# A change to a kernel

A Trainium2 kernel in raw Bass. Each change is traced through the code before it is run; then its result is given, and at the end why.

## The inputs

The reference program's inputs, by name, type and shape:

~~~text
x: float32 [4, 512, 256]
ctx_1024: float32 [4, 64, 256]
L0_attn_lambdas: float32 [6, 1, 1, 256]
L0_attn_k_A: float32 [256, 64]
L0_attn_k_B: float32 [64, 256]
L0_attn_g_A: float32 [256, 128]
L0_attn_g_B: float32 [128, 256]
L0_attn_w_A: float32 [256, 64]
L0_attn_w_B: float32 [64, 256]
L0_attn_w_miu: float32 [1, 1, 256]
L0_attn_a_A: float32 [256, 64]
L0_attn_a_B: float32 [64, 256]
L0_attn_a_time: float32 [1, 1, 256]
L0_attn_x_A: float32 [256, 192]
L0_attn_x_B: float32 [6, 32, 256]
L0_attn_x_miu: float32 [1, 1, 256]
L0_attn_x_time: float32 [4, 64]
L0_attn_gn_gamma: float32 [256]
L0_attn_gn_beta: float32 [256]
L0_attn_rW: float32 [256, 256]
L0_attn_kW: float32 [256, 256]
L0_attn_vW: float32 [256, 256]
L0_attn_oW: float32 [256, 256]
L0_xattn_Wq: float32 [16, 256, 16]
L0_xattn_bq: float32 [16, 16]
L0_xattn_Wk: float32 [16, 256, 16]
L0_xattn_bk: float32 [16, 16]
L0_xattn_Wv: float32 [16, 256, 16]
L0_xattn_bv: float32 [16, 16]
L0_xattn_Wo: float32 [256, 256]
L0_xattn_bo: float32 [256]
L0_ffn_Wg: float32 [256, 8]
L0_ffn_bg: float32 [8]
L0_ffn_W1: float32 [8, 256, 1024]
L0_ffn_W2: float32 [8, 256, 1024]
L0_ffn_W3: float32 [8, 1024, 256]
L1_attn_in_proj_w: float32 [4, 256, 1024]
L1_attn_conv_w: float32 [4, 512, 4]
L1_attn_conv_b: float32 [4, 512]
L1_attn_x_proj_w: float32 [4, 512, 48]
L1_attn_dt_proj_w: float32 [4, 16, 512]
L1_attn_dt_proj_b: float32 [4, 512]
L1_attn_A_log: float32 [4, 512, 16]
L1_attn_D: float32 [4, 512]
L1_attn_out_proj_w: float32 [4, 512, 256]
L1_attn_ln_w: float32 [4, 256]
L1_attn_ln_b: float32 [4, 256]
L1_xattn_fm_w: float32 [16, 16]
L1_xattn_fm_b: float32 [16]
L1_xattn_fc_w: float32 [256, 512]
L1_xattn_fc_b: float32 [256]
L1_ffn_ln1_g: float32 [256]
L1_ffn_ln1_b: float32 [256]
L1_ffn_w1: float32 [1024, 256]
L1_ffn_b1: float32 [1024]
L1_ffn_ln2_g: float32 [1024]
L1_ffn_ln2_b: float32 [1024]
L1_ffn_w2: float32 [256, 1024]
L1_ffn_b2: float32 [256]
~~~

## The kernel

This version passes the check below. Parts that the changes do not touch are left out, as marked.

~~~python
from contextlib import ExitStack
import numpy as np
import concourse.bass as bass
from concourse import mybir
F32 = mybir.dt.float32
BF16 = mybir.dt.bfloat16
U32 = mybir.dt.uint32
I32 = mybir.dt.int32
ALU = mybir.AluOpType
ACT = mybir.ActivationFunctionType
AX = mybir.AxisListType
ds, ts = bass.ds, bass.ts
P = 128
B, T, D = 4, 512, 256
TOK = B * T
NT = TOK // P
TPB = T // P
# ... lines 18 to 20 left out
    def __init__(self, sem, names, before=0):
        self.sem, self.names, self.next, self.before = sem, names.split(), 0, before
# ... lines 23 to 27 left out
    def at(self, name, turn=0):
        return self.sem, (turn + self.before) * len(self.names) + self.names.index(name) + 2
# ... lines 30 to 34 left out
    def sb(name, shape, dt=F32):
        return ctx.enter_context(nc.sbuf_tensor(name, shape, dt))
# ... lines 37 to 44 left out
def begin(eng, *steps):
    for s in steps:
        eng.sem_inc(s.sem, 1 + s.before * len(s.names))
# ... lines 48 to 52 left out
    sb, pb, sem = memory(nc, ctx)
# ... lines 54 to 72 left out
    sb, pb, sem = memory(nc, ctx)
# ... lines 74 to 82 left out
    at = np.arange(width)
# ... lines 84 to 133 left out
LN_VECTOR, LN_SCALAR = "lnstats lnmean lneps lnrstd lnout", "lnsqrt"
# ... lines 135 to 138 left out
        self.sd, self.rstd = sb(f"{name}_sd", [P, n]), sb(f"{name}_rstd", [P, n])
# ... lines 140 to 178 left out
        sb, pb, sem = memory(nc, ctx)
# ... lines 180 to 206 left out
        signal = lambda name, steps: Steps(sem(f"rf_{name}"), steps, 2)
# ... lines 208 to 487 left out
def rwkv_scan(nc, g, m):
# ... lines 489 to 492 left out
    with ExitStack() as ctx:
        sb, pb, sem = memory(nc, ctx)
# ... lines 495 to 520 left out
        signal = lambda name, steps: Steps(sem(f"rs_{name}"), steps, 1)
        each = lambda name: " ".join(f"{name}{h}" for h in heads) + " "
# ... lines 523 to 541 left out
        with nc.Block() as block:
# ... lines 543 to 605 left out
            def _(v):
                begin(v, dve, dvf, dvs)
                stt = nc.vector.scalar_tensor_tensor
# ... lines 609 to 799 left out
def rwkv_output(nc, g, m):
    with ExitStack() as ctx:
        sb, pb, sem = memory(nc, ctx)
# ... lines 803 to 811 left out
        signal = lambda name, steps: Steps(sem(f"ro_{name}"), steps, 1)
# ... lines 813 to 815 left out
        with nc.Block() as block:
# ... lines 817 to 881 left out
            def _(t):
                begin(t, pe)
                t.wait_ge(weights_in, 48)
                with t.Fori(0, B) as b:
# ... lines 886 to 891 left out
                    t.wait_ge(*dve_o.at("res", b - 1))
# ... lines 893 to 897 left out
def cross_attention(nc, g, m):
    UN = TPB * DC
    NPAIR = HC // 2
    NE = 4
    LAG = 3
    with ExitStack() as ctx:
        sb, pb, sem = memory(nc, ctx)
# ... lines 905 to 926 left out
        signal = lambda name, steps: Steps(sem(f"ca_{name}"), steps, 1)
# ... lines 928 to 933 left out
        with nc.Block() as block:
# ... lines 935 to 967 left out
            def _(a):
                begin(a, act_h, act_u, act_t)
                def copy_x(b):
# ... lines 971 to 974 left out
                    nc.scalar.activation(cT[:, :, :], bank[2][:, 0:D].rearrange("p (c n) -> p c n", c=DC), ACT.Copy).then_inc(*act_h("xT"))
                def projected(b):
                    a.wait_ge(*pe_u.at(f"sc{UN - 1}", b - 1))
# ... lines 978 to 983 left out
                def body(b, tail=True, following=True):
                    def at(u):
                        a.wait_ge(*pe_u.at(f"at{u}", b))
                        tl, c = u // DC, u % DC
                        nc.scalar.activation(aT[:, c, :, tl * P:(tl + 1) * P], bank[6 + u % 2][:, :].rearrange("p (j n) -> p j n", j=NPAIR), ACT.Copy).then_inc(*act_u(f"at{u}"))
                    for u in us:
                        a.wait_ge(*dve_u.at(f"sb{u}", b))
                        nc.scalar.activation(E[:, u % NE, :, :], E[:, u % NE, :, :], ACT.Exp, scale=K2 ** -0.5).then_inc(*act_u(f"ex{u}"))
# ... lines 992 to 1014 left out
            def _(v):
# ... lines 1016 to 1018 left out
                def head(b):
                    v.wait_ge(*pe_u.at(f"sc{UN - 1}", b - 1))
# ... lines 1021 to 1031 left out
                def finish(b):
# ... lines 1033 to 1036 left out
                    i.then_inc(*dve_t("res"))
# ... lines 1038 to 1070 left out
            def _(t):
# ... lines 1072 to 1088 left out
                def body(b, following=True):
                    def at(u):
                        t.wait_ge(*pool_u.at(f"nm{u}", b))
                        if u == 0:
                            t.wait_ge(*dve_t.at("res", b - 1))
                        if u >= 2:
                            t.wait_ge(*act_u.at(f"at{u - 2}", b))
                        for j in range(NPAIR):
                            i = nc.tensor.transpose(bank[6 + u % 2][:, j * P:(j + 1) * P], A[:, u % NE, 2 * j:2 * j + 2, :].rearrange("p h s -> p (h s)"), m.ident[:, :])
                        i.then_inc(*pe_u(f"at{u}"))
                    t.wait_ge(*dve_h.at("kbd", b))
                    for u in us:
                        tl, c = u // DC, u % DC
# ... lines 1102 to 1115 left out
                    t.wait_ge(*act_u.at(f"at{UN - 1}", b))
# ... lines 1117 to 1138 left out
    sb, pb, sem = memory(nc, ctx)
# ... lines 1140 to 1149 left out
def moe_route(nc, g, m):
    with ExitStack() as ctx:
        sb, pb, sem = memory(nc, ctx)
# ... lines 1153 to 1163 left out
        before, seq = sb("mr_before", [P, E8, NT]), sb("mr_seq", [P, NT, E8])
# ... lines 1165 to 1173 left out
        pe2 = Steps(sem("mr_tensor2"), "seq")
        act2 = Steps(sem("mr_scalar2"), "exp")
        dve2 = Steps(sem("mr_vector2"), "top topi topf hot label tot scan before seq pick pos over cap slot1 slot2 slot "
                     "idx diff one w1 w2")
        with nc.Block() as block:
# ... lines 1179 to 1196 left out
            def _(a):
# ... lines 1198 to 1205 left out
                nc.scalar.activation(m.route_w[:, 1, :], m.route_w[:, 1, :], ACT.Exp).then_inc(*act2("exp"))
            @block.tensor
            def _(t):
# ... lines 1209 to 1223 left out
                nc.tensor.matmul(bank[1][:, 0:P], m.ones[:, :], label[:, :, :].rearrange("p t e -> p (t e)"), start=True, stop=True).then_inc(*pe2("seq"))
            @block.vector
            def _(v):
# ... lines 1227 to 1229 left out
                tt, tsc = nc.vector.tensor_tensor, nc.vector.tensor_scalar
# ... lines 1231 to 1253 left out
                v.wait_ge(*pe2.at("seq"))
# ... lines 1255 to 1270 left out
                tsc(full(over), full(pos), float(CAP), None, ALU.is_gt).then_inc(*dve2("over"))
                last()
                tsc(full(slot), topf[:, :, 0:2].rearrange("p t k -> p k t"), float(CAP), -1.0, ALU.mult, ALU.add).then_inc(*dve2("cap"))
# ... lines 1274 to 1276 left out
                tsc(full(pos), full(slot), -1.0, float(SLOTS), ALU.mult, ALU.add).then_inc(*dve2("slot2"))
# ... lines 1278 to 1282 left out
                v.wait_ge(*act2.at("exp"))
                tsc(m.route_w[:, 0, :], m.route_w[:, 1, :], 1.0, None, ALU.add).then_inc(*dve2("one"))
# ... lines 1285 to 1288 left out
def moe_experts(nc, g, m):
    NE, FC = NE5, FC5
    disp, outs, W12, W3, w_in = m.rows_in, m.rows_out, m.W12, m.W3, m.w_in
    TURNS = E8 // NE
    with ExitStack() as ctx:
        sb, pb, sem = memory(nc, ctx)
# ... lines 1295 to 1312 left out
        dve2 = Steps(sem("me_vector2"), "y1 y2 " + LN_VECTOR)
        act2 = Steps(sem("me_scalar2"), LN_SCALAR)
        idx = lambda k, i: bass.IndirectOffsetOnAxis(ap=m.slot[:, k, i:i + 1], axis=0)
        with nc.Block() as block:
# ... lines 1317 to 1342 left out
            def _(a):
# ... lines 1344 to 1352 left out
                for n in ns:
# ... lines 1354 to 1367 left out
                    nc.scalar.activation(buf[0:CT[2][1], 2, :], bank[7][0:CT[2][1], 0:D], ACT.Copy).then_inc(*act("o"))
# ... lines 1369 to 1375 left out
            def _(v):
# ... lines 1377 to 1383 left out
                stt = nc.vector.scalar_tensor_tensor
# ... lines 1385 to 1427 left out
        sb, pb, sem = memory(nc, ctx)
# ... lines 1429 to 1435 left out
MC = DI // P
SPLIT = 8
SU, CU = DSTATE // SPLIT, 2
NBUF, NBC = 4, 3
def mamba(nc, g, m):
    TURNS = NL6 * B
    UN = SPLIT * MC // CU
    us = range(UN)
    assert MC == B
    with ExitStack() as ctx:
        sb, pb, sem = memory(nc, ctx)
# ... lines 1447 to 1477 left out
        each = lambda *names: " ".join(f"{n}{c}" for c in ms for n in names)
        per = lambda *names: " ".join(f"{n}{k}{c}" for k in us for c in "ab" for n in names)
        signal = lambda name, steps, before=2: Steps(sem(f"mb_{name}"), steps, before)
# ... lines 1481 to 1488 left out
        dve2, act2 = Steps(sem("mb_vector2"), "res " + LN_VECTOR), Steps(sem("mb_scalar2"), LN_SCALAR)
# ... lines 1490 to 1506 left out
        with nc.Block() as block:
            @block.sync
            def _(sp):
# ... lines 1510 to 1522 left out
                def load_bc(k, it):
                    e = k % HALF
                    src = scratch[it:it + 1, :, :].rearrange("o (x n) t -> (o x) n t", x=2)[:, SU * e:SU * (e + 1), :].partition_broadcast(P)
                    sp.dma_start(full(buffer(k, it)), src).then_inc(bc_in[(UN * it + k) % NBC], 16)
# ... lines 1527 to 1540 left out
                for it in range(TURNS):
                    j, l = it + 1, layer(it)
                    more, ending = j < TURNS, l + 1 < NL6
# ... lines 1544 to 1570 left out
                sp.wait_ge(*acs.at(f"dA{UN - 1}b", TURNS - 1))
# ... lines 1572 to 1633 left out
            def _(a):
                av = nc.scalar.activation
                begin(a, acf, acs, acd, act_, act2)
                def stage_x(j):
                    a.wait_ge(*pot.at("lb", j - B))
                    a.wait_ge(*ppf.at("xT", j - 1))
                    av(full(xs), tiles(j), ACT.Copy).then_inc(*acf("xs"))
# ... lines 1641 to 1645 left out
                def copy_u(j, c):
# ... lines 1647 to 1649 left out
                    av(upad[:, c, DCONV - 1:], bank[c % 2][:, :], ACT.Copy).then_inc(*acf(f"u{c}"))
                def silu_u(j, c):
# ... lines 1652 to 1655 left out
                    av(u[:, j % 2, c, :], bank[c % 2][:, :], ACT.Silu, bias=colj(j, c, CB)).then_inc(*acf(f"v{c}"))
                def silu_z(j, c):
                    a.wait_ge(*(dvg.at("gate1", j - 2) if c >= CU else dvg.at("gate0", j - 1)))
                    a.wait_ge(*ppf.at(f"z{c}", j))
                    av(sz(j, c), bank[c % 2][:, :], ACT.Silu).then_inc(*acf(f"z{c}"))
                def copy_pr(j):
                    a.wait_ge(*ppf.at("pr", j))
                    a.wait_ge(bc_out, 16 * j)
                    av(pr[:, :], bank[0][0:DTR + 2 * DSTATE, :], ACT.Copy).then_inc(*acf("pr"))
                def softplus1(j, cs):
                    if cs[0] == 0:
                        a.wait_ge(*acs.at(f"dA{UN - 1}b", j - 2))
                        a.wait_ge(*pof.at("du", j - 2))
                    for c in cs:
                        a.wait_ge(*ppf.at(f"d{c}", j))
                        av(z[:, c, :], bank[1 - c % 2][:, :], ACT.Abs, bias=colj(j, c, DTB))
                        av(delta[:, j % 2, c, :], bank[1 - c % 2][:, :], ACT.Relu, bias=colj(j, c, DTB)).then_inc(*acf(f"d{c}"))
                def softplus2(j):
                    a.wait_ge(*acf.at("d3", j))
                    av(z, z, ACT.Exp, scale=-1.0).then_inc(*acf("ze"))
                    a.wait_ge(*acf.at("ze", j))
                    a.wait_ge(*pof.at("dl", j - 1))
                    av(full(lnv), z, ACT.Ln, bias=1.0).then_inc(*acf("ln"))
                    a.wait_ge(*acf.at("ln", j))
                    av(full(lnv), full(lnv), ACT.Relu, bias=shift[:, 0:1]).then_inc(*acf("mx"))
                def softplus3(j):
                    a.wait_ge(*dvf.at("zs", j))
                    a.wait_ge(*acd.at("du1b", j - 1))
                    av(full(poly), z, ACT.Square, scale=3.0 ** -0.5, bias=shift[:, 1:2]).then_inc(*acf("sh"))
                    a.wait_ge(*acf.at("sh", j))
                    av(full(poly), full(poly), ACT.Identity, bias=shift[:, 3:4]).then_inc(*acf("sq"))
                def inputs(it, half):
                    kb, tb = before(half * HALF, it, 1)
                    a.wait_ge(*pof.at("du", it))
                    for c, part in enumerate("ab"):
                        a.wait_ge(*dvs.at(f"bx{kb}{part}", tb))
                        av(du[c][:, :], poly[:, half * CU + c, :], ACT.Copy).then_inc(*acd(f"du{half}{part}"))
                def root(turn):
                    a.wait_ge(*dvt.at("lnmean", turn))
                    av(ln.sd[:, :], ln.mv[:, :, 1], ACT.Sqrt, bias=shift[:, 2:3]).then_inc(*act_("lnsqrt"))
                a.wait_ge(all_in, 32)
                av(full(A), full(A), ACT.Exp).then_inc(prepared, 1)
                a.wait_ge(prepared, 3)
                a.wait_ge(*ppf.at("xT", -1))
                av(full(xs), tiles(0), ACT.Copy).then_inc(staged, 1)
# ... lines 1701 to 1712 left out
                for it in range(TURNS):
                    j = it + 1
                    more = j < TURNS
# ... lines 1716 to 1755 left out
            def _(v):
                tt, stt, tsc = nc.vector.tensor_tensor, nc.vector.scalar_tensor_tensor, nc.vector.tensor_scalar
# ... lines 1758 to 1764 left out
                tsc(full(A), full(A), -1.0, None, ALU.mult).then_inc(prepared, 1)
                v.wait_ge(prepared, 3)
                def clip(j):
                    v.wait_ge(*acf.at("ln", j))
                    tsc(z, z, SMALL, None, ALU.min).then_inc(*dvf("zs"))
# ... lines 1770 to 1776 left out
                def residual(turn):
# ... lines 1778 to 1782 left out
                    i.then_inc(*dvt("res"))
                    v.wait_ge(*dvt.at("res", turn))
# ... lines 1785 to 1792 left out
                def inverse(turn):
                    v.wait_ge(*act_.at("lnsqrt", turn))
                    nc.vector.reciprocal(ln.rstd[:, :], ln.sd[:, :]).then_inc(*dvt("lnrstd"))
                clip(0)
                for it in range(TURNS):
                    j = it + 1
                    more = j < TURNS
# ... lines 1800 to 1830 left out
                tt(m.x[:, :, :].rearrange("p t d -> p (t d)"), m.x[:, :, :].rearrange("p t d -> p (t d)"),
                   delta[:, :, :, :].rearrange("p a c t -> p (a c t)"), ALU.add).then_inc(*dve2("res"))
# ... lines 1833 to 1835 left out
            def _(t):
                mm = nc.tensor.matmul
                begin(t, ppf, pps, ppt)
                def x_part(j):
# ... lines 1840 to 1845 left out
                    if j > 2:
                        t.wait_ge(*dvt.at("res", j - 3))
# ... lines 1848 to 1892 left out
                for it in range(TURNS):
                    j = it + 1
                    more = j < TURNS
# ... lines 1896 to 1927 left out
                t.wait_ge(*dvt.at("res", TURNS - 2))
                out(TURNS - 1, acf.at("z3", TURNS - 1))
def feature_attention(nc, g, m):
    UN = TPB * DC
    NPAIR = HC // 2
    NE = 4
    LAG = 3
    FO = 2 * D // P
    with ExitStack() as ctx:
        sb, pb, sem = memory(nc, ctx)
# ... lines 1938 to 1957 left out
        us = range(UN)
        signal = lambda name, steps: Steps(sem(f"fa_{name}"), steps, 2)
        lagging = lambda now, late: " ".join(f"{now}{u}" + (f" {late}{u - LAG}" if u >= LAG else "") for u in us) + "".join(f" {late}{u}" for u in us[-LAG:])
        pe_h, pe_u, pe_t = signal("tensor_h", "xT z"), signal("tensor_u", lagging("sc", "at")), signal("tensor_t", "o fc")
        dve_h, dve_t = signal("vector_h", "vz kbd vbd"), signal("vector_t", "res fcb " + LN_VECTOR)
        dve_u = signal("vector_u", " ".join(f"mx{u} sb{u}" + (f" sm{u - 1} rc{u - 1}" if u else "") for u in us) + f" sm{UN - 1} rc{UN - 1}")
        act_h, act_u, act_t = signal("scalar_h", "xT qk vf"), signal("scalar_u", lagging("ex", "at")), signal("scalar_t", "o " + LN_SCALAR)
        pool_u = signal("pool_u", " ".join(f"nm{u}" for u in us))
        with nc.Block() as block:
# ... lines 1967 to 1978 left out
            def _(po):
                begin(po, pool_u)
                for b in range(B):
                    for u in us:
                        ub, tb = (u - NE, b) if u >= NE else (u - NE + UN, b - 1)
# ... lines 1984 to 1988 left out
            def _(a):
                av = nc.scalar.activation
                begin(a, act_h, act_u, act_t, m.ws_a)
                def copy_x(j):
                    a.wait_ge(*pe_h.at("z", j - 1))
                    a.wait_ge(*pe_h.at("xT", j))
                    for c in range(DC):
                        av(xT[:, c, :], bank[c][:, :], ACT.Copy)
                    av(cT[:, :, :], bank[2][:, 0:D].rearrange("p (c n) -> p c n", c=DC), ACT.Copy).then_inc(*act_h("xT"))
                def projected(j):
                    a.wait_ge(*pe_u.at(f"sc{UN - 1}", j - 2))
                    a.wait_ge(*dve_h.at("kbd", j - 2))
                    a.wait_ge(*pe_h.at("z", j))
                    for sign, (scale, bias) in enumerate(((1.0, fb), (-1.0, nfb))):
                        for c in range(DC):
                            av(kf[:, j % 2, c, sign, :], bank[2][:, c * SK:(c + 1) * SK], ACT.Exp, bias=bias[:, 0:1], scale=scale)
                            i = av(qf[:, j % 2, c, sign, :], bank[c][:, :], ACT.Exp, bias=bias[:, 0:1], scale=scale)
# ... lines 2006 to 2008 left out
                    for sign, scale in enumerate((1.0, -1.0)):
                        i = av(vf[:, sign, :], vz[:, :], ACT.Exp, scale=scale)
                    i.then_inc(*act_h("vf"))
                def values_out(b):
                    a.wait_ge(*pe_t.at("fc", b - 1))
                    a.wait_ge(*pe_t.at("o", b))
                    for c in range(FO):
                        i = av(oT[:, c, :], bank[c][:, :], ACT.Copy)
# ... lines 2017 to 2021 left out
                for b in range(B):
                    more = b + 1 < B
                    def at(u):
                        if u == 0:
                            a.wait_ge(*pe_t.at("o", b - 2))
                        a.wait_ge(*pe_u.at(f"at{u}", b))
                        tl, c = u // DC, u % DC
                        av(aT[:, b % 2, c, :, tl * P:(tl + 1) * P], bank[6 + u % 2][:, :].rearrange("p (j n) -> p j n", j=NPAIR), ACT.Copy).then_inc(*act_u(f"at{u}"))
                    for u in us:
                        a.wait_ge(*dve_u.at(f"sb{u}", b))
                        av(E[:, u % NE, :, :], E[:, u % NE, :, :], ACT.Exp, scale=D ** -0.5).then_inc(*act_u(f"ex{u}"))
                        if u >= LAG:
                            at(u - LAG)
                        if more and u == 0:
                            copy_x(b + 1)
                        if b > 1 and u == 1:
# ... lines 2038 to 2044 stand in the diff
                    if b == 1:
                        weight_casts(nc, a, m)
                ln_scalar(nc, a, dve_t, act_t, B - 2, ln)
                values_out(B - 1)
                ln_scalar(nc, a, dve_t, act_t, B - 1, ln)
            @block.vector
            def _(v):
                begin(v, dve_h, dve_u, dve_t, m.ws)
# ... lines 2053 to 2061 left out
                def key_blocks(j):
                    v.wait_ge(*pe_u.at(f"sc{UN - 1}", j - 2))
# ... lines 2064 to 2076 left out
                def residual(b):
# ... lines 2078 to 2081 left out
                    i.then_inc(*dve_t("res"))
                def finish(b):
                    v.wait_ge(*dve_t.at("res", b))
# ... lines 2085 to 2092 left out
                for b in range(B):
                    more = b + 1 < B
# ... lines 2095 to 2101 left out
                    for u in us:
# ... lines 2103 to 2106 left out
                        ub, tb = (u - NE, b) if u >= NE else (u - NE + UN, b - 1)
# ... lines 2108 to 2113 left out
                        if more and u == 3:
                            values(b + 1)
                        if more and u == 5:
                            key_blocks(b + 1)
                        if more and u == 6:
# ... lines 2119 to 2121 left out
                    sums(UN - 1)
# ... lines 2123 to 2130 left out
            def _(t):
                begin(t, pe_h, pe_u, pe_t, m.ws_p)
                flat = lambda ap: ap.rearrange("p h s -> p (h s)")
                def transposes(j):
                    t.wait_ge(*act_h.at("qk", j - 1))
                    t.wait_ge(*dve_h.at("vz", j - 1))
                    if j > 2:
                        t.wait_ge(*dve_t.at("res", j - 3))
# ... lines 2139 to 2151 left out
                def values_out(b):
                    t.wait_ge(*act_u.at(f"at{UN - 1}", b))
                    t.wait_ge(*dve_h.at("vbd", b))
                    t.wait_ge(*dve_t.at("res", b - 1))
# ... lines 2156 to 2164 left out
                def output(b, part):
                    if part == 0:
                        t.wait_ge(*act_t.at("o", b))
                    for q in (0, 1) if part == 0 else (2, 3):
                        i = product(nc, bank[q // 2][:, (q % 2) * D:(q % 2 + 1) * D], [(oT[:, c, q * P:(q + 1) * P], fcT[:, c, :]) for c in range(FO)])
                    if part:
                        i.then_inc(*pe_t("fc"))
# ... lines 2172 to 2176 left out
                for b in range(B):
                    more = b + 1 < B
                    def at(u):
                        t.wait_ge(*pool_u.at(f"nm{u}", b))
                        t.wait_ge(*(act_u.at(f"at{u - 2}", b) if u >= 2 else act_u.at(f"at{UN - 2 + u}", b - 1)))
                        for j in range(NPAIR):
                            i = nc.tensor.transpose(bank[6 + u % 2][:, j * P:(j + 1) * P], flat(A[:, u % NE, 2 * j:2 * j + 2, :]), m.ident[:, :])
                        i.then_inc(*pe_u(f"at{u}"))
                    t.wait_ge(*dve_h.at("kbd", b))
                    for u in us:
                        tl, c = u // DC, u % DC
                        t.wait_ge(*(dve_u.at(f"sb{u - 2}", b) if u >= 2 else dve_u.at(f"sb{UN - 2 + u}", b - 1)))
                        product(nc, bank[4 + u % 2][:, :], [(qf[:, b % 2, c, sign, tl * P:(tl + 1) * P], flat(Kbd[b % 2][:, c, sign, :, :])) for sign in range(2)]).then_inc(*pe_u(f"sc{u}"))
                        if u >= LAG:
                            at(u - LAG)
                        if more and u == 0:
# ... lines 2193 to 2209 stand in the diff
ROUND = 1.5 * 2.0 ** 23
HF, FC2 = 1024, 1024 // P
def tail_memory(nc, ctx, m):
    sb, pb, sem = memory(nc, ctx)
    m.w1, m.w2 = sb("qf_w1", [P, DC, HF]), sb("qf_w2", [P, FC2, D])
    m.wq1, m.wq2 = sb("qf_wq1", [P, DC, HF], BF16), sb("qf_wq2", [P, FC2, D], BF16)
    m.wsum, m.wmean, m.wscale = sb("qf_wsum", [P, 2]), sb("qf_wmean", [P, 2]), sb("qf_wscale", [P, 2])
    m.round = sb("qf_round", [P, 2])
    m.w_in = sem("qf_w_in")
    m.ws = Steps(sem("qf_weights_vector"), "sum mean clip rec r1 r2 l1 l2")
    m.ws_a, m.ws_p = Steps(sem("qf_weights_scalar"), "q1 q2"), Steps(sem("qf_weights_tensor"), "sum")
# ... lines 2221 to 2231 left out
def weight_mean(nc, v, m, total):
    v.wait_ge(*m.ws_p.at("sum"))
    nc.vector.tensor_scalar(m.wmean[:, :], total, 1.0 / (D * HF), None, ALU.mult).then_inc(*m.ws("mean"))
def weight_rounding(nc, v, m):
    tsc = nc.vector.tensor_scalar
    nc.vector.memset(m.round[:, 0:1], -ROUND)
    nc.vector.memset(m.round[:, 1:2], ROUND)
    v.wait_ge(*m.ws.at("mean"))
    tsc(m.wmean[:, :], m.wmean[:, :], 1e-5, None, ALU.max).then_inc(*m.ws("clip"))
    v.wait_ge(*m.ws.at("clip"))
    nc.vector.reciprocal(m.wscale[:, :], m.wmean[:, :]).then_inc(*m.ws("rec"))
    v.wait_ge(*m.ws.at("rec"))
    for k, w in enumerate((m.w1, m.w2)):
        tsc(full(w), full(w), m.wscale[:, k:k + 1], 1.0, ALU.mult, ALU.min).then_inc(*m.ws(f"r{k + 1}"))
    for k, w in enumerate((m.w1, m.w2)):
        v.wait_ge(*m.ws.at(f"r{k + 1}"))
        tsc(full(w), full(w), -1.0, ROUND, ALU.max, ALU.add).then_inc(*m.ws(f"l{k + 1}"))
def weight_casts(nc, a, m):
    for k, w, wq in ((1, m.w1, m.wq1), (2, m.w2, m.wq2)):
        a.wait_ge(*m.ws.at(f"l{k}"))
        nc.scalar.activation(full(wq), full(w), ACT.Identity, bias=m.round[:, 0:1]).then_inc(*m.ws_a(f"q{k}"))
def quantised_ffn(nc, g, m):
    with ExitStack() as ctx:
        sb, pb, sem = memory(nc, ctx)
        identb = sb("qf_identb", [P, P], BF16)
        rows = {n: sb(f"qf_{n}", [P, w]) for n, w in (("g1", D), ("b1n", D), ("b1", HF), ("g2", HF), ("b2n", HF), ("b2", D))}
        h1 = sb("qf_h1", [P, TPB, D])
        h1q = sb("qf_h1q", [P, TPB, D], BF16)
        h1T = sb("qf_h1T", [P, DC, T], BF16)
        h2 = sb("qf_h2", [P, 2, TPB, HF])
        h2q = sb("qf_h2q", [P, TPB, HF], BF16)
        h2T = sb("qf_h2T", [P, TPB, FC2, P], BF16)
        q1, q2 = ({n: sb(f"qf_{n}{k}", [P, TPB]) for n in ("max", "scale", "inv")} for k in (1, 2))
        lna, lnc = ln_buffers(sb, "qf_lna", TPB), ln_buffers(sb, "qf_lnc", TPB)
        stats, mv, sd, rstd = (sb(f"qf_{n}", s) for n, s in (("stats", [P, TPB, 2, 6]), ("mv", [P, TPB, 2]), ("sd", [P, TPB]), ("rstd", [P, TPB])))
        bank = [pb(f"qf_p{i}", [P, 512]) for i in range(4)]
        obank = [pb(f"qf_o{i}", [P, 512]) for i in range(2)]
        tbank = [pb(f"qf_t{i}", [P, 1024], BF16) for i in range(2)]
        norm_in, rows_in, x_out, ident_made = (sem(f"qf_{n}") for n in ("norm_in", "rows_in", "x_out", "ident_made"))
        tl = range(TPB)
        each = lambda *names: " ".join(f"{n}{q}" for q in tl for n in names)
# ... lines 2273 to 2280 stand in the diff
        dve2 = signal("vector_2", "rstd " + groups("g", "n") + " max clip rec inv")
        dve3 = signal("vector_3", "res b2 stats mean eps rstd out")
        row = lambda n, w: rows[n][:, :].rearrange("p (o n) -> p o n", o=1).broadcast_to([P, TPB, w])
        def tile(b, q):
            return m.x[:, TPB * b + q, :]
        def tiles(b):
            return m.x[:, TPB * b:TPB * b + TPB, :]
        with nc.Block() as block:
            @block.sync
            def _(sp):
# ... lines 2291 to 2293 left out
                vectors(norm_in, (("g1", "ln1_g"), ("b1n", "ln1_b")))
                vectors(rows_in, (("b1", "b1"), ("g2", "ln2_g"), ("b2n", "ln2_b"), ("b2", "b2")))
                for b in range(B):
                    sp.wait_ge(*dve3.at("out", b))
                    sp.dma_start(g["out"][b].rearrange("(t p) d -> p t d", p=P), tiles(b)).then_inc(x_out, 16)
                sp.wait_ge(x_out, 16 * B)
# ... lines 2300 to 2309 stand in the diff
                    av(full(h1q), full(h1), ACT.Identity, bias=m.round[:, 0:1]).then_inc(*act1("q"))
                    a.wait_ge(*pe1.at("h1T", j))
                    a.wait_ge(*pe1.at(f"h{TPB - 1}", j - 1))
                    av(h1T[:, :, :].rearrange("p c t -> p (c t)"), tbank[0][:, :], ACT.Copy).then_inc(*act1("h1T"))
                def gelu(j):
                    for q in tl:
                        a.wait_ge(*dve_e.at(f"e{q}", j))
                        av(h2[:, j % 2, q, :], h2[:, j % 2, q, :], ACT.Gelu).then_inc(*act1(f"g{q}"))
# ... lines 2318 to 2351 stand in the diff
                begin(v, dve_s, dve1, dve_e, dve_st, dve2, dve3)
                tt, stt, tsc = nc.vector.tensor_tensor, nc.vector.scalar_tensor_tensor, nc.vector.tensor_scalar
                def first_stats(j):
                    v.wait_ge(*dve1.at(f"g{TPB - 1}", j - 1))
                    for q in tl:
                        i = nc.vector.bn_stats(lna.stats[:, q, :], tile(j, q))
                    i.then_inc(*dve_s("stats"))
                    v.wait_ge(*dve_s.at("stats", j))
                    for q in tl:
                        i = nc.vector.bn_aggr(lna.mv[:, q, :], lna.stats[:, q, :])
                    i.then_inc(*dve_s("mean"))
                    v.wait_ge(*dve_s.at("mean", j))
                    tsc(lna.sd[:, :], lna.mv[:, :, 1], LN_EPS, None, ALU.add).then_inc(*dve_s("eps"))
                def affine(dve, j, src, h, mean, inverse, gain, offset):
                    v.wait_ge(*dve.at("rstd", j))
                    for q in tl:
                        stt(h(q), src(q), mean[:, q, 0:1], gain, ALU.subtract, ALU.mult).then_inc(*dve(f"g{q}"))
                    for q in tl:
                        v.wait_ge(*dve.at(f"g{q}", j))
                        stt(h(q), h(q), inverse[:, q:q + 1], offset, ALU.mult, ALU.add).then_inc(*dve(f"n{q}"))
                def largest(dve, j, h, sc):
                    v.wait_ge(*dve.at(f"n{TPB - 1}", j))
                    nc.vector.tensor_reduce(sc["max"][:, :], h, AX.X, ALU.max, apply_absolute_value=True).then_inc(*dve("max"))
                    v.wait_ge(*dve.at("max", j))
                    tsc(sc["max"][:, :], sc["max"][:, :], 1e-5, 1.0 / 127.0, ALU.max, ALU.mult).then_inc(*dve("clip"))
# ... lines 2377 to 2383 stand in the diff
                    largest(dve1, j, full(h1), q1)
                    v.wait_ge(*dve1.at("rec", j))
                    for q in tl:
                        tsc(h1[:, q, :], h1[:, q, :], q1["scale"][:, q:q + 1], ROUND, ALU.mult, ALU.add).then_inc(*dve1(f"low{q}"))
                    v.wait_ge(*dve_e.at(f"e{TPB - 1}", j - 1))
                    tsc(q1["inv"][:, :], q1["max"][:, :], m.wmean[:, 0:1], None, ALU.mult).then_inc(*dve1("inv"))
                def first_products(j):
                    v.wait_ge(*dve1.at("inv", j))
                    for q in tl:
                        v.wait_ge(*pe1.at(f"h{q}", j))
                        v.wait_ge(*act3.at(f"q{q}", j - 2))
                        for half in range(2):
                            cols = slice(half * 512, half * 512 + 512)
                            i = stt(h2[:, j % 2, q, cols], bank[2 * (q % 2) + half][:, :], q1["inv"][:, q:q + 1], rows["b1"][:, cols], ALU.mult, ALU.add)
                        i.then_inc(*dve_e(f"e{q}"))
                def second_stats(b):
                    v.wait_ge(*dve2.at(f"g{TPB - 1}", b - 1))
                    for q in tl:
                        v.wait_ge(*act1.at(f"g{q}", b))
                        for half in range(2):
                            i = nc.vector.bn_stats(stats[:, q, half, :], h2[:, b % 2, q, half * 512:half * 512 + 512])
                    i.then_inc(*dve_st("stats"))
                    v.wait_ge(*dve_st.at("stats", b))
                    for q in tl:
                        i = nc.vector.bn_aggr(mv[:, q, :], stats[:, q, :, :])
                    i.then_inc(*dve_st("mean"))
                    v.wait_ge(*dve_st.at("mean", b))
                    tsc(sd[:, :], mv[:, :, 1], LN_EPS, None, ALU.add).then_inc(*dve_st("eps"))
                def second_norm(b):
                    v.wait_ge(*act2.at("sqrt", b))
                    nc.vector.reciprocal(rstd[:, :], sd[:, :]).then_inc(*dve2("rstd"))
# ... lines 2415 to 2424 stand in the diff
                    for q in tl:
                        i = stt(tile(b, q), obank[q // 2][:, (q % 2) * D:(q % 2 + 1) * D], q2["inv"][:, q:q + 1], tile(b, q), ALU.mult, ALU.add)
                    i.then_inc(*dve3("res"))
                    v.wait_ge(*dve3.at("res", b))
                    tt(tiles(b), tiles(b), row("b2", D), ALU.add).then_inc(*dve3("b2"))
                    v.wait_ge(*dve3.at("b2", b))
                    v.wait_ge(*dve3.at("out", b - 1))
                    for q in tl:
                        i = nc.vector.bn_stats(lnc.stats[:, q, :], tile(b, q))
                    i.then_inc(*dve3("stats"))
                    v.wait_ge(*dve3.at("stats", b))
                    for q in tl:
                        i = nc.vector.bn_aggr(lnc.mv[:, q, :], lnc.stats[:, q, :])
                    i.then_inc(*dve3("mean"))
                    v.wait_ge(*dve3.at("mean", b))
                    tsc(lnc.sd[:, :], lnc.mv[:, :, 1], LN_EPS, None, ALU.add).then_inc(*dve3("eps"))
                def last_norm(b):
                    v.wait_ge(*act4.at("sqrt", b))
                    nc.vector.reciprocal(lnc.rstd[:, :], lnc.sd[:, :]).then_inc(*dve3("rstd"))
                    v.wait_ge(*dve3.at("rstd", b))
                    for q in tl:
                        i = tsc(tile(b, q), tile(b, q), lnc.mv[:, q, 0:1], lnc.rstd[:, q:q + 1], ALU.subtract, ALU.mult)
                    i.then_inc(*dve3("out"))
                nc.vector.tensor_copy(identb[:, :], m.ident[:, :]).then_inc(ident_made, 1)
                first_stats(0)
                v.wait_ge(norm_in, 32)
                first_quantised(0)
# ... lines 2452 to 2470 stand in the diff
            def _(t):
                begin(t, pe1, pe2)
# ... lines 2473 to 2479 stand in the diff
                    i.then_inc(*pe1("h1T"))
                def first_product(j, q):
                    if q == 0:
                        t.wait_ge(*act1.at("h1T", j))
                    t.wait_ge(*(dve_e.at(f"e{q - 2}", j) if q >= 2 else dve_e.at(f"e{q + TPB - 2}", j - 1)))
                    for half in range(2):
                        i = product(nc, bank[2 * (q % 2) + half][:, :], [(h1T[:, c, q * P:(q + 1) * P], m.wq1[:, c, half * 512:half * 512 + 512]) for c in range(DC)])
                    i.then_inc(*pe1(f"h{q}"))
# ... lines 2488 to 2499 stand in the diff
                t.wait_ge(*m.ws_a.at("q2"))
                for b in range(-1, B):
                    if b + 1 < B:
                        transposes(b + 1)
                        for q in tl:
                            first_product(b + 1, q)
                    if b >= 0:
                        second_transposes(b, 0)
                        for q in tl:
# ... lines 2509 to 2536 left out
~~~

## The check

Each version is built for the chip and then run in the instruction-level simulator with its race detector on. The run must end, and the outputs must be finite and agree with the reference within bounds. A version can fail by a data race, a semaphore race, a deadlock, NaN or inf, wrong values, a read of memory that it has not written, or a refusal by the build. The simulator fills memory that was never written with NaN and refuses most reads of bytes that still belong to an earlier tile. The race detector takes semaphore waits and drains, with what follows from them, as order. Queue order serves between TensorE's matmuls and transposes, except in the row-tile case below; on another engine it does not order a compute instruction's write after an earlier compute instruction's read, whatever the distance. It also counts as data races, when nothing orders them, two engines on one PSUM bank and 32-partition quadrant, reads included; two matmuls from different row tiles of one tiling mode into one bank and quadrant; and two Pool instructions in which different Q7 cores both read or both write the same 16 partitions, the cores being counted from each operand's start partition. A wait on an engine's compute instruction covers its earlier compute instructions. Most reads of SBUF or PSUM bytes last written under another tensor's name are refused, padding included.

## Change 1, to the kernel above

~~~diff
--- before.py
+++ after.py
@@ -2038,7 +2038,7 @@
                             ln_scalar(nc, a, dve_t, act_t, b - 2, ln)
                         if more and u == 3:
                             projected(b + 1)
-                        if b and u == 5:
+                        if b and u == 6:
                             values_out(b - 1)
                     for u in us[-LAG:]:
                         at(u)
@@ -2193,17 +2193,17 @@
                             transposes(b + 1)
                         if more and u == 2:
                             projections(b + 1)
-                        if b and u == 4:
+                        if b and u == 5:
                             values_out(b - 1)
-                        if b and u == 6:
+                        if b and u == 7:
                             output(b - 1, 0)
-                        if b and u == 7:
-                            output(b - 1, 1)
                         if b == 0 and u == 5:
                             t.wait_ge(*dve_h.at("vz", 1))
                             weight_total(nc, t, m, bank[3][:, 256:258])
                     for u in us[-LAG:]:
                         at(u)
+                        if b and u == UN - LAG:
+                            output(b - 1, 1)
                 values_out(B - 1)
                 output(B - 1, 0)
                 output(B - 1, 1)
@@ -2273,8 +2273,9 @@
         groups = lambda *names: " ".join(f"{n}{q}" for n in names for q in tl)
         signal = lambda name, steps: Steps(sem(f"qf_{name}"), steps, 2)
         pe1, pe2 = signal("tensor_1", "h1T " + each("h")), signal("tensor_2", "h2T0 " + " ".join(f"h2T{q + 1} o{q}" for q in tl[:-1]) + f" o{TPB - 1}")
-        act1, act2 = signal("scalar_1", "sqrt q h1T " + each("g")), signal("scalar_2", "sqrt")
-        act3, act4 = signal("scalar_3", each("r") + " " + each("q") + " " + each("h2T")), signal("scalar_4", "sqrt")
+        act0, act1, act2 = signal("scalar_0", "sqrt"), signal("scalar_1", "q h1T " + each("g")), signal("scalar_2", "sqrt")
+        actr, act3, act4 = signal("scaled", each("r")), signal("scalar_3", each("q")), signal("scalar_4", "sqrt")
+        acth = signal("copies", each("h2T"))
         dve_s = signal("vector_stats1", "stats mean eps")
         dve1 = signal("vector_1", "rstd " + groups("g", "n") + " max clip rec " + each("low") + " inv")
         dve_e, dve_st = signal("vector_e", each("e")), signal("vector_stats2", "stats mean eps")
@@ -2300,10 +2301,10 @@
             @block.scalar
             def _(a):
                 av = nc.scalar.activation
-                begin(a, act1, act2, act3, act4)
+                begin(a, act0, act1, act2, actr, act3, act4, acth)
                 def first_sqrt(j):
                     a.wait_ge(*dve_s.at("eps", j))
-                    av(lna.sd[:, :], lna.sd[:, :], ACT.Sqrt).then_inc(*act1("sqrt"))
+                    av(lna.sd[:, :], lna.sd[:, :], ACT.Sqrt).then_inc(*act0("sqrt"))
                 def first_half(j):
                     a.wait_ge(*dve1.at(f"low{TPB - 1}", j))
                     a.wait_ge(*pe1.at("h1T", j - 1))
@@ -2318,34 +2319,41 @@
                 def second_sqrt(b):
                     a.wait_ge(*dve_st.at("eps", b))
                     av(sd[:, :], sd[:, :], ACT.Sqrt).then_inc(*act2("sqrt"))
-                def second_half(b):
+                def scaled(b):
                     a.wait_ge(*dve2.at("rec", b))
                     for q in tl:
-                        av(h2[:, b % 2, q, :], h2[:, b % 2, q, :], ACT.Identity, scale=q2["scale"][:, q:q + 1], bias=m.round[:, 1:2]).then_inc(*act3(f"r{q}"))
+                        av(h2[:, b % 2, q, :], h2[:, b % 2, q, :], ACT.Identity, scale=q2["scale"][:, q:q + 1], bias=m.round[:, 1:2]).then_inc(*actr(f"r{q}"))
+                def cast(b):
                     for q in tl:
-                        a.wait_ge(*act3.at(f"r{q}", b))
+                        a.wait_ge(*actr.at(f"r{q}", b))
                         a.wait_ge(*pe2.at(f"h2T{q}", b - 1))
                         av(h2q[:, q, :], h2[:, b % 2, q, :], ACT.Identity, bias=m.round[:, 0:1]).then_inc(*act3(f"q{q}"))
+                def copies(b):
                     for q in tl:
                         a.wait_ge(*pe2.at(f"h2T{q}", b))
                         a.wait_ge(*pe2.at(f"o{q}", b - 1))
-                        av(h2T[:, q, :, :].rearrange("p c t -> p (c t)"), tbank[q % 2][:, :], ACT.Copy).then_inc(*act3(f"h2T{q}"))
+                        av(h2T[:, q, :, :].rearrange("p c t -> p (c t)"), tbank[q % 2][:, :], ACT.Copy).then_inc(*acth(f"h2T{q}"))
                 def last_sqrt(b):
                     a.wait_ge(*dve3.at("eps", b))
                     av(lnc.sd[:, :], lnc.sd[:, :], ACT.Sqrt).then_inc(*act4("sqrt"))
                 first_sqrt(0)
                 first_half(0)
                 gelu(0)
+                second_sqrt(0)
                 for b in range(B):
-                    if b + 1 < B:
+                    more = b + 1 < B
+                    if more:
                         first_sqrt(b + 1)
-                    second_sqrt(b)
+                        first_half(b + 1)
                     if b:
                         last_sqrt(b - 1)
-                    if b + 1 < B:
-                        first_half(b + 1)
+                    if more:
                         gelu(b + 1)
-                    second_half(b)
+                        scaled(b)
+                        second_sqrt(b + 1)
+                    cast(b)
+                    if more:
+                        copies(b)
                 last_sqrt(B - 1)
             @block.vector
             def _(v):
@@ -2377,7 +2385,7 @@
                     v.wait_ge(*dve.at("clip", j))
                     nc.vector.reciprocal(sc["scale"][:, :], sc["max"][:, :]).then_inc(*dve("rec"))
                 def first_quantised(j):
-                    v.wait_ge(*act1.at("sqrt", j))
+                    v.wait_ge(*act0.at("sqrt", j))
                     nc.vector.reciprocal(lna.rstd[:, :], lna.sd[:, :]).then_inc(*dve1("rstd"))
                     v.wait_ge(*act1.at("q", j - 1))
                     affine(dve1, j, lambda q: tile(j, q), lambda q: h1[:, q, :], lna.mv, lna.rstd, rows["g1"][:, :], rows["b1n"][:, :])
@@ -2415,10 +2423,21 @@
                     h = lambda q: h2[:, b % 2, q, :]
                     affine(dve2, b, h, h, mv, rstd, rows["g2"][:, :], rows["b2n"][:, :])
                 def second_largest(b):
-                    v.wait_ge(*act3.at(f"r{TPB - 1}", b - 1))
+                    v.wait_ge(*actr.at(f"r{TPB - 1}", b - 1))
                     largest(dve2, b, h2[:, b % 2, :, :], q2)
                     v.wait_ge(*dve3.at("res", b - 1))
                     tsc(q2["inv"][:, :], q2["max"][:, :], m.wmean[:, 1:2], None, ALU.mult).then_inc(*dve2("inv"))
+                def last_scaled():
+                    b = B - 1
+                    v.wait_ge(*dve2.at("rec", b))
+                    for q in tl:
+                        tsc(h2[:, b % 2, q, :], h2[:, b % 2, q, :], q2["scale"][:, q:q + 1], ROUND, ALU.mult, ALU.add).then_inc(*actr(f"r{q}"))
+                def last_copies():
+                    b = B - 1
+                    for q in tl:
+                        v.wait_ge(*pe2.at(f"h2T{q}", b))
+                        v.wait_ge(*pe2.at(f"o{q}", b - 1))
+                        nc.vector.tensor_copy(h2T[:, q, :, :].rearrange("p c t -> p (c t)"), tbank[q % 2][:, :]).then_inc(*acth(f"h2T{q}"))
                 def second_products(b):
                     v.wait_ge(*dve2.at("inv", b))
                     v.wait_ge(*pe2.at(f"o{TPB - 1}", b))
@@ -2452,19 +2471,24 @@
                 v.wait_ge(rows_in, 64)
                 first_products(0)
                 for b in range(B):
-                    if b + 1 < B:
+                    more = b + 1 < B
+                    second_stats(b)
+                    if more:
                         first_stats(b + 1)
-                    second_stats(b)
+                    second_norm(b)
+                    if more:
+                        first_quantised(b + 1)
+                    second_largest(b)
+                    if not more:
+                        last_scaled()
                     if b:
                         second_products(b - 1)
-                    second_norm(b)
+                    if more:
+                        first_products(b + 1)
+                    else:
+                        last_copies()
                     if b:
                         last_norm(b - 1)
-                    if b + 1 < B:
-                        first_quantised(b + 1)
-                    second_largest(b)
-                    if b + 1 < B:
-                        first_products(b + 1)
                 second_products(B - 1)
                 last_norm(B - 1)
             @block.tensor
@@ -2473,7 +2497,7 @@
                 def transposes(j):
                     t.wait_ge(*act1.at("q", j))
                     for q in range(2):
-                        t.wait_ge(*act3.at(f"h2T{TPB - 2 + q}", j - 2))
+                        t.wait_ge(*acth.at(f"h2T{TPB - 2 + q}", j - 2))
                     for c in range(DC):
                         for q in tl:
                             i = nc.tensor.transpose(tbank[0][:, c * T + q * P:c * T + (q + 1) * P], h1q[:, q, c * P:(c + 1) * P], identb[:, :])
@@ -2488,12 +2512,12 @@
                 def second_transposes(b, q):
                     t.wait_ge(*act3.at(f"q{q}", b))
                     if q >= 2:
-                        t.wait_ge(*act3.at(f"h2T{q - 2}", b))
+                        t.wait_ge(*acth.at(f"h2T{q - 2}", b))
                     for c in range(FC2):
                         i = nc.tensor.transpose(tbank[q % 2][:, c * P:(c + 1) * P], h2q[:, q, c * P:(c + 1) * P], identb[:, :])
                     i.then_inc(*pe2(f"h2T{q}"))
                 def second_product(b, q):
-                    t.wait_ge(*act3.at(f"h2T{q}", b))
+                    t.wait_ge(*acth.at(f"h2T{q}", b))
                     t.wait_ge(*dve3.at("res", b - 1))
                     product(nc, obank[q // 2][:, (q % 2) * D:(q % 2 + 1) * D], [(h2T[:, q, c, :], m.wq2[:, c, :]) for c in range(FC2)]).then_inc(*pe2(f"o{q}"))
                 t.wait_ge(ident_made, 1)
~~~

### Trace

**Step 1. The diff, hunk by hunk.**
- Scalar, `feature_attention`: `values_out(b - 1)` moves from u == 5 to u == 6 (reads banks 0–3, writes oT).
- Tensor, `feature_attention`: `values_out` moves from u == 4 to 5, `output(·, 0)` from 6 to 7, and `output(·, 1)` from u == 7 to after `at(UN - LAG)` in the tail (banks 0–3, pe_t o/fc).
- Signals: act1 loses sqrt to a new act0. act3 splits into actr (r), act3 (q) and acth (h2T).
- Scalar begin list and `first_sqrt` use act0.
- Scalar body: `second_half` becomes `scaled`, `cast` and `copies`; the loop is reordered and `second_sqrt` runs one turn ahead.
- `first_quantised` waits on act0.
- `second_largest` waits on actr. New Vector functions are `last_scaled` (writes h2, increments actr) and `last_copies` (reads tbank, writes h2T, increments acth).
- Vector loop reordered: stats, norm, `first_quantised` and `second_largest` now precede `second_products(b - 1)`.
- Tensor: `transposes`, `second_transposes` and `second_product` wait on acth.

**Step 2. feature_attention moves.** UN = 4·2 = 8, LAG = 3, so UN - LAG = 5 and the tail runs at(5), at(6), at(7). Does the Tensor–Scalar exchange still turn? For b = 1, Tensor issues `values_out(0)` at u = 5. Scalar reaches its `values_out(0)` at u = 6, after `a.wait_ge(*dve_u.at(f"sb{u}", b))`; sb6 needs sc6, which Tensor issues after its own `values_out`. Tensor's `output(0, 0)` at u = 7 waits on act_t "o", and Scalar gives that before ex7. Then at(5) on Tensor waits for nm5 and act at3; Scalar issues at(3) at u = 6 ahead of `values_out`. No cycle in the printed part. Where Vector's residual waits for fc is left out, as are the bank waits inside `projections`, so nothing is concluded there.

**Step 3. Counts of the split signals.** `at` gives (turn + before)·len + index + 2; `begin` sets 1 + before·len. With before = 2:
- act0: starts at 3, first sqrt makes 4; at("sqrt", 0) = 2·1 + 0 + 2 = 4.
- act1: six names, starts at 13; at("q", 0) = 14, the first increment.
- actr, act3, acth: four names each, start at 9; index 0 of turn 0 is 10.

All three are in Scalar's begin list, and each call order matches its names. The counts agree.

**Step 4. Scalar against Vector, turn 0.** Scalar: sqrt0, half0, gelu0, `second_sqrt(0)`, sqrt(1), `first_half(1)`, `gelu(1)`, `scaled(0)`, `second_sqrt(1)`, `cast(0)`, `copies(0)`. Vector: `second_stats(0)`, `first_stats(1)`, `second_norm(0)`, `first_quantised(1)`, `second_largest(0)`, `first_products(1)`.
- `second_norm(0)` waits act2 sqrt(0), issued before Scalar's loop after eps(0), which `second_stats(0)` supplies.
- `first_quantised(1)` waits act0 sqrt(1), fed by `first_stats(1)`.
- `first_products(1)` waits pe1 h(1); Tensor's `transposes(1)` needs act1 q(1), given by `first_half(1)`.
- `gelu(1)` waits e(1), and `scaled(0)` waits rec(0), already issued.
- `second_sqrt(1)` waits eps(1), in Vector's turn 1 `second_stats(1)`, which needs only gelu(1) and g3(0).

Turn 0 completes.

**Step 5. Overwrites in turn 0.** Is h2 safe? `first_products(1)` writes h2 half 1, `scaled(0)` half 0; `scaled(0)` follows rec(0), hence the max reduction and the affine steps. Is q2["inv"] safe? `second_largest` holds `v.wait_ge(*dve3.at("res", b - 1))` before its `tsc(q2["inv"]...)`, protecting the old value until `second_products(b - 1)` has read it. For b = 0 the target is (−1 + 2)·7 + 0 + 2 = 9, below the starting 15, so it passes.

**Step 6. That wait in turn 1.** Which instruction meets it now? In the new Vector loop:

    second_norm(b)
    if more:
        first_quantised(b + 1)
    second_largest(b)
    ...
    if b:
        second_products(b - 1)

At b = 1 `second_largest(1)` waits for dve3.at("res", 0) = (0 + 2)·7 + 0 + 2 = 16. The semaphore stands at 15 from `begin(v, ..., dve3)`. The increment to 16 is `i.then_inc(*dve3("res"))`, in `second_products(0)`, which Vector issues only after `second_largest(1)` returns. Formerly `second_products(b - 1)` preceded `second_largest(b)`, so the wait was already ordered ahead.

Can anything else raise it? Every printed `then_inc(*dve3(...))` is in `second_products` or `last_norm`, both on Vector and both later in its stream. The diff keeps the wait as a context line. Vector therefore waits for itself.

**Step 7. Does Vector reach that point?** In turn 1: `second_stats(1)` needs gelu(1). `first_stats(2)` needs dve1 g3(1), done. `second_norm(1)` needs act2 sqrt(1), which Scalar issues before `cast(0)`. `first_quantised(2)` needs act0 sqrt(2), issued by Scalar after `copies(0)`. Copies(0) need h2T(0), from Tensor after q(0), with `o` of turn −1 pre-counted. Nothing blocks before `largest(dve2, 1, ...)`, whose actr r3(0) is `scaled(0)`. Vector arrives and stops. Scalar then halts at `last_sqrt(0)`, which waits for dve3 eps(0); sync waits for dve3 out(0).

**Step 8. Remaining places.** `last_scaled` is an SBUF `tensor_scalar` with a pointer scalar and an immediate, and `last_copies` reads PSUM into SBUF; the Trainium skill's PSUM page allows VectorE such reads. Both semaphores pass from Scalar to Vector at b = 3: r3(2) is waited for in `second_largest(3)`, so actr is ordered. For acth, Vector waits for h2T(3), but a direct wait on Scalar's last acth increment is not printed there. Tensor's h2T2(3) and h2T3(3) follow waits on the new acth values, and `second_products(2)` follows o3(2), whose product waited for acth h2T3(2); the order follows through that. Neither function is reached.

**Step 9. Weighing.** The self-wait in `second_largest(1)` is certain on every schedule, since B = 4 makes turn 1 unavoidable and one queue carries both instructions. No printed race precedes it. The moves in feature attention rest partly on unseen lines but show no fault. The forecast is a hang in the quantised FFN's second turn.

Verdict before the run: it deadlocks (chance of passing: 3 in 100).

### Result

The version deadlocked.

~~~text
DeadlockException: Deadlock detected!
simulate(): machine quiescent with 53 timeline(s) still parked — deadlock:
  core 0 I-19153: parked on SemWait { wait: SyncWait { sync_type: semaphore, id: 239, ant_name: Some("qf_vector_3"), wait_mode: sem_ge_imm, wait_value: Some(22), wait_reg: None }, receive_overhead_ns: 0 }
  core 0 I-19244: parked on SemWait { wait: SyncWait { sync_type: semaphore, id: 239, ant_name: Some("qf_vector_3"), wait_mode: sem_ge_imm, wait_value: Some(20), wait_reg: None }, receive_overhead_ns: 8 }
  core 0 I-19604: parked on SemWait { wait: SyncWait { sync_type: semaphore, id: 239, ant_name: Some("qf_vector_3"), wait_mode: sem_ge_imm, wait_value: Some(16), wait_reg: None }, receive_overhead_ns: 7 }
[cut]
~~~

## Trying a fix

Step 6 found this fault. The printed waits on qf_vector_3 match: 16 is Vector's res(0), 20 Scalar's eps(0), 22 sync's out(0); the other timelines are cut. The inv write and its guard have to follow second_products(b - 1), within turn b.

~~~diff
--- before.py
+++ after.py
@@ -2426,4 +2426,5 @@
                     v.wait_ge(*actr.at(f"r{TPB - 1}", b - 1))
                     largest(dve2, b, h2[:, b % 2, :, :], q2)
+                def second_inverse(b):
                     v.wait_ge(*dve3.at("res", b - 1))
                     tsc(q2["inv"][:, :], q2["max"][:, :], m.wmean[:, 1:2], None, ALU.mult).then_inc(*dve2("inv"))
@@ -2484,4 +2485,5 @@
                     if b:
                         second_products(b - 1)
+                    second_inverse(b)
                     if more:
                         first_products(b + 1)
~~~

res(b - 1) is now issued before the wait for it, and inv(b) stays between rec(b) and the next rstd, so the dve2 counts hold. q2["max"] keeps turn b's value until inv(b) reads it; the next reduction waits for n3(b + 1), a later count. The remaining risk is a race that the hang hid, in the semaphores passed to Vector in turn 3. The printed waits order these, so a pass is likely. Chance of passing: 84 in 100.

The patched version passed the check.

The pass confirms that `second_inverse(b)` behind `second_products(b - 1)` frees Vector, and that nothing later in the changed order halts or races in the check; the patched version was not run on a chip. The patch cures the fault and keeps every line of the change's new order. It gives up only the early place of the `q2["inv"]` write, which now follows the wait for `o3` of turn b − 1. No hunk was tested alone.

## Why change 1 failed

The rule comes from the code: an engine's stream cannot pass a wait whose sole increment lies later in that stream. Before the change, the same wait was protected by `second_products(b - 1)` standing earlier in the loop. A chip would hang too (not run); the Trainium skill's page on debugging hangs names unsatisfiable semaphore waits as a usual cause.

The trace in hindsight. The forecast of a hang was right. Steps 6 and 7 decided it, and both hold: the only producer stood later on Vector, and Vector gets there.

Step 2 left the exchange in `feature_attention` partly open because lines were left out. The first result showed that the run got as far as `quantised_ffn` without halting in those moves; the patched version keeps them, and it passed. Step 8's order for `last_scaled` and `last_copies` was not reached in the failing run; the patched version keeps both functions, with the `inv` write now between them, and it passed.

To carry over. When calls on one engine are reordered, take each wait on that engine's own semaphore and check that its increment still comes earlier in the stream; if the wait guards a buffer against its reader, either keep the writer behind the reader, or give the buffer a second copy and make the wait one turn older.
